# Self-attention setup block: constant rows of the stacked key tile written by full-height copies instead of a clear plus copies, with the setup loads reordered

A Trainium2 kernel in raw Bass, reviewed for correctness before it was run.

## The reference

~~~python
import numpy as np
import jax
import jax.numpy as jnp
def _softmax(x, axis=-1):
    return jax.nn.softmax(x, axis=axis)
def _gelu(x):
    return jax.nn.gelu(x, approximate=True)
def _silu(x):
    return jax.nn.silu(x)
def _sigmoid(x):
    return jax.nn.sigmoid(x)
def _layernorm(x, axis=-1, eps=1e-05):
    m = jnp.mean(x, axis=axis, keepdims=True)
    v = jnp.var(x, axis=axis, keepdims=True)
    return (x - m) / jnp.sqrt(v + eps)
def _scatter_add(tgt, idx, src, axis=0):
    return tgt.at[idx].add(src)
def _segment_sum(src, seg, n):
    return jax.ops.segment_sum(src, seg, n)
kernel_name = 'mk_decoder_postln_d1_seqx_r4_3b5641'
def setup_inputs(seed: int=0):
    np.random.seed(seed)
    _w = jnp.asarray
    def _rec_inputs():
        import jax
        import jax.numpy as jnp
        _rk = jax.random.key(seed)
        x = -0.0002928 + 1 * jax.random.normal(jax.random.fold_in(_rk, 1), (8, 512, 256), jnp.float32)
        _lenS = 512 - jax.random.randint(jax.random.fold_in(_rk, 7), (8,), 0, max(1, 512 // 4) + 1, jnp.int32)
        _lenS2 = 512 - jax.random.randint(jax.random.fold_in(_rk, 8), (8,), 0, max(1, 512 // 4) + 1, jnp.int32)
        _ctx_1024P = jax.random.normal(jax.random.fold_in(_rk, 11), (8, 16, 256), jnp.float32)
        _ctx_1024c = jax.random.dirichlet(jax.random.fold_in(_rk, 511), 0.3 * jnp.ones((16,), jnp.float32), (8, 512))
        _ctx_1024t = jnp.einsum('bsk,bkd->bsd', _ctx_1024c, _ctx_1024P)
        _ctx_1024t = _ctx_1024t * jax.lax.rsqrt(jnp.mean(jnp.square(_ctx_1024t)) + 1e-12) * 0.953939
        ctx_1024 = -1.39393e-06 + 0.999914 * (_ctx_1024t + 0.3 * jax.random.normal(jax.random.fold_in(_rk, 611), (8, 512, 256), jnp.float32))
        return (x, ctx_1024)
    x, ctx_1024 = _rec_inputs()
    def _L0_attn_setup():
        import math
        import jax, jax.numpy as jnp
        import numpy as np
        NUM_BUCKETS = 32
        MAX_DISTANCE = 128
        def relative_position_bucket(relative_position, num_buckets=NUM_BUCKETS, max_distance=MAX_DISTANCE):
            num_buckets = num_buckets // 2
            rel_buckets = (relative_position > 0).astype(jnp.int32) * num_buckets
            rp = jnp.abs(relative_position)
            max_exact = num_buckets // 2
            is_small = rp < max_exact
            rp_large = max_exact + (jnp.log(rp.astype(jnp.float32) / max_exact) / math.log(max_distance / max_exact) * (num_buckets - max_exact)).astype(jnp.int32)
            rp_large = jnp.minimum(rp_large, num_buckets - 1)
            return rel_buckets + jnp.where(is_small, rp, rp_large)
        def compute_bias(q_len, k_len, rel_bias_table):
            ctx = jnp.arange(q_len)[:, None]
            mem = jnp.arange(k_len)[None, :]
            buckets = relative_position_bucket(mem - ctx)
            bias = rel_bias_table[buckets]
            return jnp.transpose(bias, (2, 0, 1))[None]
        key = jax.random.key(seed)
        k1, k2, k3, k4 = jax.random.split(key, 4)
        B, N, E, H = (4, 512, 256, 16)
        x = jax.random.normal(k1, (B, N, E), dtype=jnp.float32)
        w_qkv = jax.random.normal(k2, (3 * E, E), dtype=jnp.float32) * E ** (-0.5)
        w_proj = jax.random.normal(k3, (E, E), dtype=jnp.float32) * E ** (-0.5)
        b_proj = jnp.zeros((E,), dtype=jnp.float32)
        rel_bias_table = jax.random.normal(k4, (NUM_BUCKETS, H), dtype=jnp.float32)
        return {'x': x, 'w_qkv': w_qkv, 'w_proj': w_proj, 'b_proj': b_proj, 'rel_bias_table': rel_bias_table}
    _L0_attn_all = _L0_attn_setup()
    _L0_attn_in = {k: v for k, v in _L0_attn_all.items() if k in ('w_qkv', 'w_proj', 'b_proj', 'rel_bias_table')}
    del _L0_attn_all
    def _L0_xattn_setup():
        import jax, jax.numpy as jnp
        import numpy as np
        H = 16
        key = jax.random.key(seed)
        kq, kk, kv = jax.random.split(key, 3)
        B, S, D = (2, 512, 256)
        Q = jax.random.normal(kq, (B, S, D), dtype=jnp.float32)
        K = jax.random.normal(kk, (B, S, D), dtype=jnp.float32)
        V = jax.random.normal(kv, (B, S, D), dtype=jnp.float32)
        return {'Q': Q, 'K': K, 'V': V}
    _L0_xattn_all = _L0_xattn_setup()
    _L0_xattn_in = {k: v for k, v in _L0_xattn_all.items() if k in ()}
    del _L0_xattn_all
    def _L0_ffn_setup():
        import jax, jax.numpy as jnp
        import numpy as np
        E, D, F = (8, 256, 1024)
        B, S = (4, 512)
        def _layernorm(x, g, b, eps=1e-05):
            mu = jnp.mean(x, axis=-1, keepdims=True)
            var = jnp.var(x, axis=-1, keepdims=True)
            return (x - mu) * jax.lax.rsqrt(var + eps) * g + b
        key = jax.random.key(seed)
        ks = jax.random.split(key, 5)
        return {'input_features': jax.random.normal(ks[0], (B, S, D), jnp.float32), 'centroids': jax.random.normal(ks[1], (E, D), jnp.float32) * 0.1, 'ln_g': jnp.ones((E, D), jnp.float32), 'ln_b': jnp.zeros((E, D), jnp.float32), 'w1': jax.random.normal(ks[2], (E, F, D), jnp.float32) * (1.0 / np.sqrt(D).astype(np.float32)), 'b1': jnp.zeros((E, F), jnp.float32), 'w2': jax.random.normal(ks[3], (E, D, F), jnp.float32) * (1.0 / np.sqrt(F).astype(np.float32)), 'b2': jnp.zeros((E, D), jnp.float32)}
    _L0_ffn_all = _L0_ffn_setup()
    _L0_ffn_in = {k: v for k, v in _L0_ffn_all.items() if k in ('centroids', 'ln_g', 'ln_b', 'w1', 'b1', 'w2', 'b2')}
    del _L0_ffn_all
    return {'x': x, 'ctx_1024': ctx_1024, 'L0_attn_w_qkv': _L0_attn_in['w_qkv'], 'L0_attn_w_proj': _L0_attn_in['w_proj'], 'L0_attn_b_proj': _L0_attn_in['b_proj'], 'L0_attn_rel_bias_table': _L0_attn_in['rel_bias_table'], 'L0_ffn_centroids': _L0_ffn_in['centroids'], 'L0_ffn_ln_g': _L0_ffn_in['ln_g'], 'L0_ffn_ln_b': _L0_ffn_in['ln_b'], 'L0_ffn_w1': _L0_ffn_in['w1'], 'L0_ffn_b1': _L0_ffn_in['b1'], 'L0_ffn_w2': _L0_ffn_in['w2'], 'L0_ffn_b2': _L0_ffn_in['b2']}
def reference(x, ctx_1024, L0_attn_w_qkv, L0_attn_w_proj, L0_attn_b_proj, L0_attn_rel_bias_table, L0_ffn_centroids, L0_ffn_ln_g, L0_ffn_ln_b, L0_ffn_w1, L0_ffn_b1, L0_ffn_w2, L0_ffn_b2):
    import jax
    import jax.numpy as jnp
    def _L0_attn_ref(x, w_qkv, w_proj, b_proj, rel_bias_table):
        import math
        import jax, jax.numpy as jnp
        import numpy as np
        NUM_BUCKETS = 32
        MAX_DISTANCE = 128
        def relative_position_bucket(relative_position, num_buckets=NUM_BUCKETS, max_distance=MAX_DISTANCE):
            num_buckets = num_buckets // 2
            rel_buckets = (relative_position > 0).astype(jnp.int32) * num_buckets
            rp = jnp.abs(relative_position)
            max_exact = num_buckets // 2
            is_small = rp < max_exact
            rp_large = max_exact + (jnp.log(rp.astype(jnp.float32) / max_exact) / math.log(max_distance / max_exact) * (num_buckets - max_exact)).astype(jnp.int32)
            rp_large = jnp.minimum(rp_large, num_buckets - 1)
            return rel_buckets + jnp.where(is_small, rp, rp_large)
        def compute_bias(q_len, k_len, rel_bias_table):
            ctx = jnp.arange(q_len)[:, None]
            mem = jnp.arange(k_len)[None, :]
            buckets = relative_position_bucket(mem - ctx)
            bias = rel_bias_table[buckets]
            return jnp.transpose(bias, (2, 0, 1))[None]
        B, N, C = x.shape
        H = rel_bias_table.shape[1]
        D = C // H
        scale = D ** (-0.5)
        qkv = x @ w_qkv.T
        qkv = qkv.reshape(B, N, 3, H, D)
        q, k, v = (jnp.transpose(qkv, (2, 0, 3, 1, 4))[i] for i in range(3))
        scores = jnp.einsum('bhqd,bhkd->bhqk', q, k) * scale
        scores = scores + compute_bias(N, N, rel_bias_table)
        attn = jax.nn.softmax(scores, axis=-1)
        out = jnp.einsum('bhqk,bhkd->bhqd', attn, v)
        out = jnp.transpose(out, (0, 2, 1, 3)).reshape(B, N, C)
        out = out @ w_proj.T + b_proj
        return out
    def _L0_xattn_ref(Q, K, V):
        import jax, jax.numpy as jnp
        import numpy as np
        H = 16
        B, S, D = Q.shape
        dh = D // H
        q = Q.reshape(B, S, H, dh)
        k = K.reshape(B, S, H, dh)
        v = V.reshape(B, S, H, dh)
        scale = 1.0 / np.float32(np.sqrt(D))
        scores = jnp.einsum('bqhd,bkhd->bhqk', q, k) * scale
        attn = jax.nn.softmax(scores, axis=-1)
        out = jnp.einsum('bhqk,bkhd->bqhd', attn, v)
        return out.reshape(B, S, D)
    def _L0_ffn_ref(input_features, centroids, ln_g, ln_b, w1, b1, w2, b2):
        import jax, jax.numpy as jnp
        import numpy as np
        E, D, F = (8, 256, 1024)
        B, S = (4, 512)
        def _layernorm(x, g, b, eps=1e-05):
            mu = jnp.mean(x, axis=-1, keepdims=True)
            var = jnp.var(x, axis=-1, keepdims=True)
            return (x - mu) * jax.lax.rsqrt(var + eps) * g + b
        Bf, Sf, Df = input_features.shape
        x = input_features.reshape(-1, Df)
        aff = x @ centroids.T
        assign = jnp.argmax(aff, axis=1)
        order = jnp.argsort(assign)
        xs = x[order]
        es = assign[order]
        alpha = jax.nn.sigmoid(jnp.take_along_axis(aff[order], es[:, None], axis=1))
        nE = centroids.shape[0]
        y = jnp.zeros_like(xs)
        for e in range(nE):
            h = _layernorm(xs, ln_g[e], ln_b[e])
            h = jax.nn.relu(h @ w1[e].T + b1[e])
            ye = xs + h @ w2[e].T + b2[e]
            y = y + jnp.where((es == e)[:, None], ye, 0.0)
        out_sorted = alpha * y + (1.0 - alpha) * xs
        inv = jnp.argsort(order)
        return out_sorted[inv].reshape(Bf, Sf, Df)
    x = _layernorm(x + _L0_attn_ref(x, L0_attn_w_qkv, L0_attn_w_proj, L0_attn_b_proj, L0_attn_rel_bias_table), axis=-1)
    x = _layernorm(x + _L0_xattn_ref(x, ctx_1024, ctx_1024), axis=-1)
    x = _layernorm(x + _L0_ffn_ref(x, L0_ffn_centroids, L0_ffn_ln_g, L0_ffn_ln_b, L0_ffn_w1, L0_ffn_b1, L0_ffn_w2, L0_ffn_b2), axis=-1)
    return x
_drawn_inputs = setup_inputs
def setup_inputs(seed=0):
    import zlib
    import numpy as np
    out = dict(_drawn_inputs(seed))
    spreads = {'L0_attn_b_proj': (0.0, 0.1),
     'L0_ffn_ln_g': (1.0, 0.2),
     'L0_ffn_ln_b': (0.0, 0.276),
     'L0_ffn_b1': (0.0, 0.274),
     'L0_ffn_b2': (0.0, 0.1)}
    factors = {}
    for name, (base, spread) in spreads.items():
        noise = np.random.default_rng([zlib.crc32(name.encode()), seed]).standard_normal(out[name].shape)
        drawn = base * np.exp(spread * noise) if base else spread * noise
        out[name] = jnp.asarray(drawn.astype(out[name].dtype))
    for name, factor in factors.items():
        out[name] = (out[name] * factor).astype(out[name].dtype)
    return out
~~~

## The kernel before

This version passed the check below.

Parts that the change does not touch are left out, as marked.

~~~python
import concourse.bass as bass
import numpy as np
from concourse import mybir
from concourse.alu_op_type import AluOpType as ALU
from contextlib import ExitStack
ACT = mybir.ActivationFunctionType
AX = mybir.AxisListType
F32 = mybir.dt.float32
F32R = mybir.dt.float32r
I32 = mybir.dt.int32
BF16 = mybir.dt.bfloat16
U32 = mybir.dt.uint32
B, N, C = 8, 512, 256
H, D = 16, 16
P = 128
NC = N // P
DC = C // P
G = H // 4
PAIRS = G // 2
EPS = 1e-5
E, F = 8, 1024
T_ALL = B * N
TILE = 512
MOST_TILES = T_ALL // TILE + E - 1
TILES = MOST_TILES + 3
LAG = 3
ROW = C + 1
FC = F // P
W_COLS = DC * F
PARAMS = 2 * DC + FC + DC
BUCKETS, MAX_DISTANCE = 32, 128
FAR = 91
REACH = P - 1 + FAR - 1
BAND = P + 2 * (FAR - 1)
SPAN = 2 * REACH + 1
PARTS_ROWS = 3 * D
CONST_ROW = 64
FAR_ROWS = 2 * NC
SHIFT_ROW = CONST_ROW + FAR_ROWS
ROWS = 96
SELF_SCALE = D ** -0.5
SAFE_SCORE, SAFE_BIAS = 40.0, 20.0
CROSS_SCALE = 1.0 / float(np.float32(np.sqrt(C)))
def bucket_of(rel):
    half = BUCKETS // 2
    exact = half // 2
    rp = np.abs(rel)
    large = exact + (np.log(np.maximum(rp, 1).astype(np.float32) / np.float32(exact))
                     / np.float32(np.log(MAX_DISTANCE / exact)) * np.float32(half - exact)).astype(np.int32)
    return (rel > 0) * half + np.where(rp < exact, rp, np.minimum(large, half - 1))
def band_of(c):
    lo, hi = P * c - (FAR - 1), P * c + P + FAR - 1
    return max(lo, 0), min(hi, N), max(-lo, 0)
def wait(eng, s, value, passed=None):
# ... lines 55 to 59 left out
    if passed is not None:
        eng.sem_inc(passed, 1)
def load_cross_slot(sp, scratch, kst, qst, b, g, loaded):
    for dst, name, order in ((kst, "ctx_parts", (0, 1, 0)), (qst, "x1_parts", (0, 0, 1))):
        for r, part in enumerate(order):
            src = scratch[name][bass.ds(b, 1), part, 64 * g:64 * g + 64].rearrange("o (h d) n -> d (o h) n", d=D)
            sp.dma_start(dst[D * r:D * r + D, 4 * g:4 * g + 4, :].bitcast(F32), src).then_inc(loaded, 16)
def self_attention(nc, io, scratch, kst, qst, vals, passed):
    sp_passed, pe_passed, dve_passed, pool_passed = passed
    ctx = ExitStack()
    sb = lambda name, shape, dt=F32: ctx.enter_context(nc.sbuf_tensor(name, shape, dt))
    sem = lambda name: ctx.enter_context(nc.semaphore(name))
    with ctx:
        probs = sb("probs", [P, 2, 4, N])
        vnat = sb("vnat", [P, NC, C])
        strip = sb("strip", [P, H, BAND])
        strip_rows = sb("strip_rows", [P, H, BAND])
        squares = sb("squares", [P, 4, N], BF16)
        norm_sel = sb("norm_sel", [P, 4, P], BF16)
        sides = sb("sides", [P, 2])
        norm_max = sb("norm_max", [P, 1])
        norm_side = sb("norm_side", [P, 2])
        norm_all = sb("norm_all", [P, 2])
        bound = sb("bound", [1, 1])
        table_big = sb("table_big", [BUCKETS, 1])
        general = sb("general", [1, 1], I32)
        maxima = sb("maxima", [P, NC, H])
        w_qkv = sb("w_qkv", [P, DC, 3 * C])
        w_out = sb("w_out", [P, PAIRS, C])
        bias_out = sb("bias_out", [P, C])
        ident = sb("ident", [P, P])
        xT = sb("xT", [P, DC, N])
        xnat = sb("xnat", [P, NC, C])
        xb = sb("xb", [P, NC, C])
        ctxT = sb("ctxT", [P, DC, N])
        ctx_hi = sb("ctx_hi", [P, DC, N], F32R)
        parts = [sb(f"parts{i}", [P, 2, N], F32R) for i in range(2)]
# ... lines 97 to 102 left out
        x1 = sb("x1", [P, NC, C])
        stats = sb("stats", [P, NC, 6])
        mv = sb("mv", [P, NC, 2])
        rstd = sb("rstd", [P, NC])
        veps = sb("veps", [P, NC])
        minus_half = sb("minus_half", [P, NC])
        sc = [ctx.enter_context(nc.psum_tensor(f"sc{i}", [P, N], F32)) for i in range(4)]
        ot = [ctx.enter_context(nc.psum_tensor(f"ot{i}", [P, N], F32)) for i in range(2)]
        ms = [ctx.enter_context(nc.psum_tensor(f"ms{i}", [P, N], F32)) for i in range(2)]
        ld_strip, ld_strip_rows, ld_reverse, flipped, flip_read, rows_read = (sem(n) for n in (
            "ld_strip", "ld_strip_rows", "ld_reverse", "flipped", "flip_read", "rows_read"))
        reverse = x1[:, 0, 0:P]
        flip_banks = (ot[0], ot[1], sc[0], sc[1])
        with ExitStack() as c0:
            s0 = lambda name: c0.enter_context(nc.semaphore(name))
            ld_w, ld_tab, ld_kc, ld_far, ld_x = s0("ld_w"), s0("ld_tab"), s0("ld_kc"), s0("ld_far"), s0("ld_x")
            cleared, rel_mm, rel_sb, far_mm, far_hi, far_lo = (s0(n) for n in (
                "cleared", "rel_mm", "rel_sb", "far_mm", "far_hi", "far_lo"))
            table_read, table_done = s0("table_read"), s0("table_done")
            st_rel, st_far = s0("st_rel"), s0("st_far")
            ld_sel = s0("ld_sel")
            tmp = ExitStack()
            t = lambda name, shape, dt=F32: tmp.enter_context(nc.sbuf_tensor(name, shape, dt))
            with tmp:
                table = probs[0:BUCKETS, 0, 0, 0:H]
                far_tab = probs[0:2, 0, 1, 0:H]
                onehot = probs[0:BUCKETS, 0, 2, 0:SPAN]
                krows = probs[CONST_ROW:ROWS, 0, 3, :]
                onehot_back = probs[0:BUCKETS, 0, 3, 0:SPAN]
                table_abs = probs[0:BUCKETS, 1, 0, 0:1]
                table_max = probs[0:BUCKETS, 1, 0, 1:2]
                far_mask = [onrm[0:2, 0, :], onrm[0:2, 1, :]] + [t[0:2].rearrange("p q f -> p (q f)") for t in (turned, normed)]
                norm_sel_f32 = probs[:, 1, 3, :].rearrange("p (i m) -> p i m", i=4)
                rel_row = xr[0:H, 0:2, :].rearrange("p a b -> p (a b)")[:, 0:SPAN]
                rel_back = xr[0:H, 2:4, :].rearrange("p a b -> p (a b)")[:, 0:SPAN]
                flat = strip_rows[0:H].rearrange("p h j -> p (h j)")
                fhi = flat[:, 0:NC * N].rearrange("p (c n) -> p c n", c=NC)
                flo = flat[:, NC * N:2 * NC * N].rearrange("p (c n) -> p c n", c=NC)
                block = c0.enter_context(nc.Block())
                @block.sync
                def _(sp):
                    sp.dma_start(table, io["table"]).then_inc(ld_tab, 16)
                    sp.dma_start(onehot, io["onehot"]).then_inc(ld_tab, 16)
                    sp.dma_start(onehot_back, io["onehot_back"]).then_inc(ld_tab, 16)
                    sp.dma_start(norm_sel_f32, io["norm_sel"]).then_inc(ld_sel, 16)
                    sp.dma_start(sides[:], io["sides"]).then_inc(ld_w, 16)
                    sp.dma_start(far_tab[0:1], io["table"][BUCKETS - 1:BUCKETS]).then_inc(ld_tab, 16)
                    sp.dma_start(far_tab[1:2], io["table"][BUCKETS // 2 - 1:BUCKETS // 2]).then_inc(ld_tab, 16)
                    for c in range(NC):
                        sp.dma_start(far_mask[c], io["far_mask"][:, c]).then_inc(ld_tab, 16)
                    sp.dma_start(krows, io["krows"]).then_inc(ld_kc, 16)
                    sp.dma_start(reverse, io["reverse"]).then_inc(ld_reverse, 16)
                    sp.dma_start(w_qkv[:], io["w_qkvT"].rearrange("(c p) n -> p c n", p=P)).then_inc(ld_w, 16)
                    sp.dma_start(w_out[:], io["w_projT"].rearrange("g p n -> p g n")).then_inc(ld_w, 16)
                    sp.dma_start(bias_out[:], io["b_proj"].rearrange("(a n) -> a n", a=1).to_broadcast([P, C])).then_inc(ld_w, 16)
                    sp.dma_start(ident[:], io["ident"]).then_inc(ld_w, 16)
                    sp.dma_start(xT[:], io["xT"][0].rearrange("(c p) n -> p c n", p=P)).then_inc(ld_x, 16)
                    sp.dma_start(ctxT[:], io["ctxT"][0].rearrange("(c p) n -> p c n", p=P)).then_inc(ld_x, 16)
                    sp.dma_start(xnat[:], io["x"][0].rearrange("(c p) n -> p c n", p=P)).then_inc(ld_x, 16)
                    sp.wait_ge(rel_sb, 1)
                    sp.dma_start(scratch["rel"][0], rel_row).then_inc(st_rel, 16)
                    sp.dma_start(scratch["rel"][1], rel_back).then_inc(st_rel, 16)
                    sp.wait_ge(st_rel, 32)
                    rel = scratch["rel"]
                    sp.dma_start(strip[:], bass.AP(rel.tensor, 0, [[1, P], [SPAN, H], [1, BAND]])).then_inc(ld_strip, 16)
                    sp.wait_ge(far_hi, 1)
                    sp.wait_ge(far_lo, 1)
                    far = scratch["far"]
                    sp.dma_start(far[:, 0].rearrange("c h n -> h c n"), fhi).then_inc(st_far, 16)
                    sp.dma_start(far[:, 1].rearrange("c h n -> h c n"), flo).then_inc(st_far, 16)
                    sp.wait_ge(st_far, 32)
                    sp.dma_start(strip_rows[:], bass.AP(rel.tensor, H * SPAN, [[1, P], [SPAN, H], [1, BAND]])).then_inc(ld_strip_rows, 16)
                    sp.wait_ge(cleared, 2)
                    sp.dma_start(qst[CONST_ROW:SHIFT_ROW].bitcast(F32), far.rearrange("c s h n -> (c s) h n")).then_inc(ld_far, 16)
                    sp.dma_start(scratch["zero"], qst[ROWS - 2:ROWS, 0:4, :].bitcast(F32)).then_inc(ld_far, 16)
                    sp.wait_ge(ld_far, 32)
                    sp.wait_ge(ld_w, 80)
                    sp.wait_ge(ld_x, 48)
                @block.tensor
                def _(pe):
                    pe.wait_ge(ld_tab, 16 * (5 + NC))
                    nc.tensor.matmul(ms[0][0:H, 0:SPAN], table, onehot, start=True, stop=True)
                    nc.tensor.matmul(ms[1][0:H, 0:SPAN], table, onehot_back, start=True, stop=True).then_inc(rel_mm, 1)
                    for c in range(NC):
                        last = nc.tensor.matmul(sc[c][0:H, :], far_tab, far_mask[c], start=True, stop=True)
                    last.then_inc(far_mm, 1)
                @block.scalar
                def _(act):
                    act.wait_ge(far_mm, 1)
                    for c in range(NC):
                        last = nc.scalar.activation(fhi[:, c, :].bitcast(F32R), sc[c][0:H, :], ACT.Copy, scale=1.0 / SELF_SCALE)
                    last.then_inc(far_hi, 1)
                @block.vector
                def _(dve):
                    dve.wait_ge(rel_mm, 1)
                    nc.vector.tensor_scalar(rel_row, ms[0][0:H, 0:SPAN], 1.0 / SELF_SCALE, None, ALU.mult)
                    nc.vector.tensor_scalar(rel_back, ms[1][0:H, 0:SPAN], 1.0 / SELF_SCALE, None, ALU.mult).then_inc(rel_sb, 1)
                    nc.vector.tensor_reduce(table_abs, table, AX.X, ALU.max, apply_absolute_value=True).then_inc(table_read, 1)
                    nc.vector.memset(kst[0:ROWS].bitcast(F32), 0.0).then_inc(cleared, 1)
                    dve.wait_ge(far_hi, 1)
                    for c in range(NC):
                        last = nc.vector.scalar_tensor_tensor(
                            out=flo[:, c, :].bitcast(F32R), in0=sc[c][0:H, :], scalar=1.0 / SELF_SCALE,
                            in1=fhi[:, c, :], op0=ALU.mult, op1=ALU.subtract)
                    last.then_inc(far_lo, 1)
                    dve.wait_ge(ld_sel, 16)
                    nc.vector.tensor_copy(norm_sel[:], norm_sel_f32)
                    dve.wait_ge(ld_kc, 16)
                    dve.wait_ge(table_done, 1)
                    dve.wait_ge(cleared, 3)
                    for h in range(H):
                        nc.vector.tensor_copy(kst[CONST_ROW:ROWS, h, :], krows)
                    nc.vector.memset(minus_half[:], -0.5)
                @block.gpsimd
                def _(pool):
                    nc.gpsimd.memset(qst[0:ROWS].bitcast(F32), 0.0).then_inc(cleared, 1)
                    nc.gpsimd.memset(vals[:], 1.0).then_inc(cleared, 1)
                    pool.wait_ge(table_read, 1)
                    nc.gpsimd.partition_all_reduce(table_max, table_abs, BUCKETS, bass.bass_isa.ReduceOp.max).then_inc(table_done, 1)
                    pool.wait_ge(table_done, 1)
                    nc.gpsimd.tensor_scalar(table_big[:], table_max, SAFE_BIAS, 1e30, ALU.is_gt, ALU.mult)
        qk_mm, qk_hi, qk_lo, v_mm, v_nat, v_ready = (sem(n) for n in (
            "qk_mm", "qk_hi", "qk_lo", "v_mm", "v_nat", "v_ready"))
        st_parts = [sem("st_q"), sem("st_k")]
        ld_slot = [sem(f"ld_slot{g}") for g in range(G)]
        scored, biased, exped, summed, ot_read, on_ready = (sem(n) for n in (
            "scored", "biased", "exped", "summed", "ot_read", "on_ready"))
        turn1, norm1, norm2 = sem("turn1"), sem("norm1"), sem("norm2")
        out_mm, out_read, have_stat, have_mv, have_rstd, have_x1 = (sem(n) for n in (
            "out_mm", "out_read", "have_stat", "have_mv", "have_rstd", "have_x1"))
        xt_mm, xt_hi, xt_lo = sem("xt_mm"), sem("xt_hi"), sem("xt_lo")
        st_x1, st_xp = sem("st_x1"), [sem("st_xp0"), sem("st_xp1")]
        ld_xT, ld_xnat, xb_ready = sem("ld_xT"), sem("ld_xnat"), sem("xb_ready")
        ld_ctx, ctx_split, st_ctx = sem("ld_ctx"), sem("ctx_split"), sem("st_ctx")
        squared, norm_mm, norm_read, norm_sided, norm_reduced, have_bound, flagged = (sem(n) for n in (
            "squared", "norm_mm", "norm_read", "norm_sided", "norm_reduced", "have_bound", "flagged"))
        shift_hi_ready = sem("shift_hi_ready")
        row_mm, row_max, turned_max, split_max, st_shift, ld_shift = (sem(n) for n in (
            "row_mm", "row_max", "turned_max", "split_max", "st_shift", "ld_shift"))
# ... lines 242 to 244 left out
        SLOT_LOADS = 7 * 16
        ROW_UNITS = H * NC
        pad = xnat[:].rearrange("p c n -> p (c n)")[:, 0:E * T_ALL // P].bitcast(I32)
        shift_hi = turned[0:H].rearrange("p q f -> p (q f)")
        shift_lo = onrm[0:H, PAIRS - 1, :]
        BLOCKS = G * NC
        UNITS = 4 * BLOCKS
# ... lines 252 to 258 left out
        def _(sp):
# ... lines 260 to 265 left out
            def load_slot(b, g):
# ... lines 267 to 269 left out
                for r, part in enumerate((0, 1, 0)):
                    src = qkp[1, part, 64 * g:64 * g + 64].rearrange("(h d) n -> d h n", d=D)
                    sp.dma_start(kst[D * r:D * r + D, 4 * g:4 * g + 4, :].bitcast(F32), src).then_inc(ld_slot[g], 16)
                for r, part in enumerate((0, 0, 1)):
                    src = qkp[0, part, 64 * g:64 * g + 64].rearrange("(h d) n -> d h n", d=D)
                    sp.dma_start(qst[D * r:D * r + D, 4 * g:4 * g + 4, :].bitcast(F32), src).then_inc(ld_slot[g], 16)
                sp.dma_start(qst[SHIFT_ROW:SHIFT_ROW + 2, 4 * g:4 * g + 4, :].bitcast(F32), scratch["zero"]).then_inc(ld_slot[g], 16)
            def put_maxima(b):
                flag = sp.value_load(general[0:1, 0:1], min_val=0, max_val=1)
                with sp.If(flag > 0):
# ... lines 280 to 283 left out
                    for g in range(G):
                        wait(sp, ld_slot[g], SLOT_LOADS * (b + 1), sp_passed)
                    sp.dma_start(qst[SHIFT_ROW:SHIFT_ROW + 2].bitcast(F32), scratch["shift"]).then_inc(ld_shift, 16)
                with sp.Else():
                    sp.sem_inc(st_shift, 32)
                    sp.sem_inc(ld_shift, 16)
            def body(b, before, behind):
                wait(sp, flagged, b + 1, sp_passed)
                put_maxima(b)
                if before:
                    wait(sp, xb_ready, b, sp_passed)
                    sp.dma_start(xnat[:], io["x"][bass.ds(b, 1)].rearrange("o (c p) n -> p (o c) n", p=P)).then_inc(ld_xnat, 16)
                if behind:
                    for i in range(4):
# ... lines 298 to 303 left out
                wait(sp, ctx_split, b + 1, sp_passed)
                for part, src in enumerate((ctx_hi[:].bitcast(F32), ctxT[:])):
                    sp.dma_start(scratch["ctx_parts"][bass.ds(b, 1), part].rearrange("o (c p) n -> p (o c) n", p=P), src).then_inc(st_ctx, 16)
                if behind:
# ... lines 308 to 310 left out
                    wait(sp, st_ctx, 32 * (b + 1), sp_passed)
                    sp.dma_start(ctxT[:], io["ctxT"][bass.ds(b + 1, 1)].rearrange("o (c p) n -> p (o c) n", p=P)).then_inc(ld_ctx, 16)
                if before:
                    for i in (1, 0):
# ... lines 315 to 331 left out
            for g in range(G):
                load_cross_slot(sp, scratch, kst, qst, 0, g, ld_cross)
            sp.wait_ge(have_x1, B)
            sp.dma_start(scratch["x1"][B - 1].rearrange("(c p) n -> p c n", p=P), x1[:]).then_inc(st_x1, 16)
# ... lines 336 to 346 left out
        def _(pe):
            def scores(b, k):
# ... lines 349 to 351 left out
                for j in range(4):
                    h = 4 * g + j
                    wait(pe, exped, UNITS * b + 4 * k + j - 3)
                    nc.tensor.matmul(sc[j][:], kst[0:ROWS, h, P * c:P * c + P], qst[0:ROWS, h, :],
                                     start=True, stop=True).then_inc(scored, 1)
            def weigh(b, k):
# ... lines 358 to 362 left out
                for j in range(4):
                    last = nc.tensor.matmul(ot[g % 2][32 * j:32 * j + 32, :], vals[:, c, 4 * g + j, :],
                                            probs[:, k % 2, j, :], start=(c == 0), stop=(c == NC - 1))
                last.then_inc(summed, 1)
            def project_qk(b, i):
# ... lines 368 to 387 left out
            def project_out(b, t):
# ... lines 389 to 394 left out
                for pair in range(PAIRS):
                    last = nc.tensor.matmul(ms[i][:, C * (t % 2):C * (t % 2) + C], onrm[:, pair, P * t:P * t + P], w_out[:, pair, :],
                                            start=(pair == 0), stop=(pair == PAIRS - 1))
                if t % 2:
                    last.then_inc(out_mm, 1)
            def turn_x1(b, i):
# ... lines 401 to 404 left out
                for t in range(NC):
                    last = nc.tensor.transpose(ms[i][:, P * t:P * t + P], x1[:, t, P * i:P * i + P], ident[:])
                last.then_inc(xt_mm, 1)
            def square_norms(b):
                wait(pe, v_nat, 2 * b + 1)
                pe.wait_ge(squared, 4 * (b + 1))
                for i in range(4):
                    last = nc.tensor.matmul(ms[0][:], norm_sel[:, i, :], squares[:, i, :], start=(i == 0), stop=(i == 3))
                last.then_inc(norm_mm, 1)
            def find_maxima(b):
                flag = pe.value_load(general[0:1, 0:1], min_val=0, max_val=1)
                with pe.If(flag > 0):
# ... lines 417 to 419 left out
                    for h in range(H):
                        for t in range(NC):
                            if h > 0:
                                pe.wait_ge(row_max, ROW_UNITS * b + NC * (h - 1) + t + 1)
                            lo, hi, at = band_of(t)
                            nc.tensor.matmul(sc[t][:], qst[0:ROWS, h, P * t:P * t + P], kst[0:ROWS, h, :], start=True, stop=False)
                            nc.tensor.matmul(sc[t][:, lo:hi], ident[:], strip_rows[:, h, at:at + hi - lo],
                                             start=False, stop=True).then_inc(row_mm, 1)
                    pe.wait_ge(row_max, ROW_UNITS * (b + 1))
                    for t in range(NC):
                        last = nc.tensor.transpose(sc[0][0:H, P * t:P * t + P], maxima[:, t, :], ident[:])
                    last.then_inc(turned_max, 1)
                    pe.wait_ge(split_max, b + 1)
# ... lines 433 to 459 left out
            square_norms(0)
            pe.wait_ge(ld_reverse, 16)
            for n in range(2 * H):
                tile, h = (strip, n) if n < H else (strip_rows, n - H)
# ... lines 464 to 467 left out
                elif n >= 4:
                    pe.wait_ge(flip_read, n - 3)
                nc.tensor.matmul(flip_banks[n % 4][:, 0:BAND], reverse, tile[:, h, :], start=True, stop=True).then_inc(flipped, 1)
            pe.wait_ge(rows_read, H)
            batches(pe, body)
# ... lines 473 to 478 left out
        def _(act):
            def exps(b, k):
                for j in range(4):
                    act.wait_ge(biased, UNITS * b + 4 * k + j + 1)
                    if j == 0:
                        wait(act, summed, BLOCKS * b + k - 1)
                    nc.scalar.activation(probs[:, k % 2, j, :], sc[j][:], ACT.Exp, scale=SELF_SCALE).then_inc(exped, 1)
            def high_qk(b, i):
                act.wait_ge(qk_mm, 4 * b + i + 1)
# ... lines 488 to 520 left out
        def _(dve):
# ... lines 522 to 535 left out
            def divide_sums(b, g):
                dve.wait_ge(norm1, G * b + g + 1)
                half = normed[:, :, D * (g % 2):D * (g % 2) + D]
                nc.vector.tensor_tensor(half, turned[:, :, 0:D], rden[:].rearrange("p (q o) -> p q o", o=1).to_broadcast([P, 4 * NC, D]),
                                        ALU.mult).then_inc(norm2, 1)
            def turn_back(b, pair):
# ... lines 542 to 668 left out
        def _(pool):
# ... lines 670 to 685 left out
            def split_ctx(b):
                wait(pool, ld_ctx, 16 * b, pool_passed)
                wait(pool, st_ctx, 32 * b, pool_passed)
                nc.gpsimd.tensor_copy(ctx_hi[:], ctxT[:]).then_inc(ctx_hi_ready, 1)
                wait(pool, ctx_hi_ready, b + 1, pool_passed)
                nc.gpsimd.tensor_tensor(ctxT[:].bitcast(F32R), ctxT[:], ctx_hi[:].bitcast(F32), ALU.subtract).then_inc(ctx_split, 1)
            def decide(b):
                wait(pool, norm_read, b + 1, pool_passed)
                nc.gpsimd.tensor_scalar(norm_side[:], sides[:], norm_max[:, 0:1], None, ALU.mult).then_inc(norm_sided, 1)
                wait(pool, norm_sided, b + 1, pool_passed)
                nc.gpsimd.partition_all_reduce(norm_all[:], norm_side[:], P, bass.bass_isa.ReduceOp.max).then_inc(norm_reduced, 1)
# ... lines 697 to 721 left out
            pool.wait_ge(scored, UNITS * B)
            nc.gpsimd.memset(qst[CONST_ROW:ROWS].bitcast(F32), 0.0).then_inc(far_cleared, 1)
            pool.wait_ge(far_cleared, 1)
            inverse_deviation(B - 1)
def weight_parts(memory):
    return [memory[:, H // 2 * i:H // 2 * (i + 1), :].rearrange("p (m a) n -> p m (a n)", m=2) for i in range(2)]
def cross_attention(nc, io, scratch, kst, qst, vals, raw0, plan, passed):
    sp_passed, pe_passed, dve_passed, pool_passed = passed
    ctx = ExitStack()
    sb = lambda name, shape, dt=F32: ctx.enter_context(nc.sbuf_tensor("x_" + name, shape, dt))
    sem = lambda name: ctx.enter_context(nc.semaphore("x_" + name))
    with ctx:
# ... lines 734 to 782 left out
        sc = [ctx.enter_context(nc.psum_tensor(f"x_sc{i}", [P, N], F32)) for i in range(4)]
        ot = [ctx.enter_context(nc.psum_tensor(f"x_ot{i}", [P, N], F32)) for i in range(2)]
        ms = [ctx.enter_context(nc.psum_tensor(f"x_ms{i}", [P, N], F32)) for i in range(2)]
        ld_ident, ld_later = sem("ld_ident"), sem("ld_later")
        LATER = 9 * 16
        with ExitStack() as c0:
            s0 = lambda name: c0.enter_context(nc.semaphore("x_" + name))
# ... lines 790 to 793 left out
            def _(sp):
                sp.dma_start(vnat[:], io["ctx"][0].rearrange("(c p) n -> p c n", p=P)).then_inc(ld_v0, 16)
                sp.dma_start(earlier_f32, io["earlier"]).then_inc(ld_earlier, 16)
                sp.dma_start(ident[:], io["ident"]).then_inc(ld_ident, 16)
                sp.dma_start(x1[:], scratch["x1"][0].rearrange("(c p) n -> p c n", p=P)).then_inc(ld_later, 16)
                sp.dma_start(centroids[:], io["centroidsT"].rearrange("(c p) n -> p c n", p=P)).then_inc(ld_later, 16)
# ... lines 800 to 831 left out
        SLOT_LOADS = 7 * 16
        ROW_UNITS = H * NC
        BLOCKS = G * NC
        UNITS = 4 * BLOCKS
        DSTEPS = 4 + NC
# ... lines 837 to 848 left out
        def _(sp):
            def load_slot(b, g):
                wait(sp, scored, UNITS * (b - 1) + 16 * (g + 1), sp_passed)
                load_cross_slot(sp, scratch, kst, qst, b, g, ld_slot[g])
                sp.dma_start(qst[SHIFT_ROW:SHIFT_ROW + 2, 4 * g:4 * g + 4, :].bitcast(F32), scratch["zero"]).then_inc(ld_slot[g], 16)
            def put_maxima(b):
                flag = sp.value_load(general[0:1, 0:1], min_val=0, max_val=1)
                with sp.If(flag > 0):
# ... lines 857 to 860 left out
                    for g in range(G):
                        wait(sp, ld_slot[g], SLOT_LOADS * b, sp_passed)
                    sp.dma_start(qst[SHIFT_ROW:SHIFT_ROW + 2].bitcast(F32), scratch["shift"]).then_inc(ld_shift, 16)
                with sp.Else():
                    sp.sem_inc(st_shift, 32)
# ... lines 866 to 987 left out
        def _(act):
            def exps(b, k):
                for j in range(4):
                    act.wait_ge(scored, UNITS * b + 4 * k + j + 1)
                    if j == 0:
                        wait(act, summed, BLOCKS * b + k - 1)
                    nc.scalar.activation(probs[:, k % 2, j, :], sc[j][:], ACT.Exp, scale=CROSS_SCALE).then_inc(exped, 1)
            def keep_x2T(b, i):
                act.wait_ge(xt_mm, 2 * b + i + 1)
# ... lines 997 to 1235 left out
def expert_ffn(nc, io, scratch, kst, qst, raw0, plan, passed):
    sp_passed, pe_passed, dve_passed, pool_passed = passed
    ctx = ExitStack()
    sb = lambda name, shape, dt=F32: ctx.enter_context(nc.sbuf_tensor("f_" + name, shape, dt))
    sems = []
    def sem(name):
        sems.append(ctx.enter_context(nc.semaphore("f_" + name)))
        return sems[-1]
    two = lambda name, shape, dt=F32: [sb(f"{name}{s}", shape, dt) for s in range(2)]
    with ctx:
        raw = [raw0, sb("raw1", [P, 2, W_COLS])]
        (w_hi0, w_lo0), (w_hi1, w_lo1) = weight_parts(kst), weight_parts(qst)
        w_hi, w_lo = [w_hi0, w_hi1], [w_lo0, w_lo1]
        par = two("par", [P, PARAMS])
# ... lines 1250 to 1267 left out
        minus_half = sb("minus_half", [P, NC])
        ident = sb("ident", [P, P])
        h_ps = [ctx.enter_context(nc.psum_tensor(f"f_h_ps{i}", [P, N], F32)) for i in range(LAG + 1)]
        y_ps = [ctx.enter_context(nc.psum_tensor(f"f_y_ps{i}", [P, N], F32)) for i in range(DC)]
        turn_ps = [ctx.enter_context(nc.psum_tensor(f"f_turn_ps{i}", [P, N], F32)) for i in range(DC)]
        ld_ident = sem("ld_ident")
        ld_get, gathered, ld_put = [sem("ld_get0"), sem("ld_get1")], [sem("gathered0"), sem("gathered1")], sem("ld_put")
        ld_w, ld_par = [sem("ld_w0"), sem("ld_w1")], [sem("ld_par0"), sem("ld_par1")]
        w_hi_ready, w1_lo_ready, w2_lo_ready = sem("w_hi_ready"), sem("w1_lo_ready"), sem("w2_lo_ready")
        st_in, mv_in_ready, veps_in, have_rstd_in, have_xhat, kept = (sem(n) for n in (
# ... lines 1278 to 1311 left out
        def _(sp):
# ... lines 1313 to 1331 left out
            def load_w(i, s):
# ... lines 1333 to 1335 left out
                for m in range(2):
                    sp.dma_start(raw[s][:, m, :], io["w_all"][bass.ds(e, 1), :, m].rearrange("o p n -> (o p) n")).then_inc(ld_w[s], 16)
            def finish(i, s):
                load_put(i - 1)
            load_ids(0, 0, 0)
            load_ids(1, 1, 0)
            sp.dma_start(ident[:], io["ident"]).then_inc(ld_ident, 16)
            sp.dma_start(par[0][:], io["params"][0]).then_inc(ld_par[0], 16)
            sp.wait_ge(gathered[0], 16 * NC)
# ... lines 1345 to 1348 left out
            for s in range(2):
                wait(sp, ld_par[s], 16 * ((count + 2 - s) // 2), sp_passed)
                wait(sp, ld_w[s], 32 * ((count + 1 + s) // 2), sp_passed)
                wait(sp, ld_get[s], 16 * ((count + 3 - s) // 2), sp_passed)
        @block.tensor
        def _(pe):
# ... lines 1355 to 1380 left out
            def turn_in(i):
# ... lines 1382 to 1384 left out
                for d in range(DC):
                    for t in range(NC):
                        last = nc.tensor.transpose(turn_ps[d][:, P * t:P * t + P], xhat[:, t, P * d:P * d + P], ident[:])
                    last.then_inc(in_mm, 1)
            def turn_out(i):
# ... lines 1390 to 1392 left out
                for t in range(NC):
                    for d in range(DC):
                        at = C * (t % 2) + P * d
                        last = nc.tensor.transpose(turn_ps[t // 2][:, at:at + P], y[:, d, P * t:P * t + P], ident[:])
                    if t % 2:
                        last.then_inc(out_mm, 1)
# ... lines 1399 to 1413 left out
        def _(act):
            def split_w(i, s, n, m):
                act.wait_ge(ld_w[s], 32 * (n + s))
                wait(act, y_mm, FC * (i - 1))
                nc.scalar.activation(w_hi[s][:, m, :], raw[s][:, m, :], ACT.Copy).then_inc(w_hi_ready, 1)
# ... lines 1419 to 1576 left out
            gather(0, 0, 0)
            gather(1, 1, 0)
            rstd_of(0, mv_in, mv_in_ready, veps_in, rstd_in, have_xhat, have_rstd_in)
            count = tiles(pool, step, lambda i, s: finish_rows(i - 1))
            for s in range(2):
                wait(pool, gathered[s], 16 * NC * ((count + 3 - s) // 2), pool_passed)
def decoder_layer(nc, io, scratch):
    with ExitStack() as stack:
        passed = [stack.enter_context(nc.semaphore(name + "_passed")) for name in ("sp", "pe", "dve", "pool")]
        plan = stack.enter_context(nc.sbuf_tensor("plan", [1, 3, TILES], I32))
        kst = stack.enter_context(nc.sbuf_tensor("kst", [P, H, N], F32R))
        qst = stack.enter_context(nc.sbuf_tensor("qst", [P, H, N], F32R))
        vals = stack.enter_context(nc.sbuf_tensor("vals", [P, NC, H, 2 * D], F32))
        self_attention(nc, io, scratch, kst, qst, vals, passed)
        raw0 = stack.enter_context(nc.sbuf_tensor("raw0", [P, 2, W_COLS], F32))
        cross_attention(nc, io, scratch, kst, qst, vals, raw0, plan, passed)
        expert_ffn(nc, io, scratch, kst, qst, raw0, plan, passed)
def shape_constants():
    v = np.arange(SPAN)
    onehot = (bucket_of(REACH - v)[None] == np.arange(BUCKETS)[:, None]).astype(np.float32)
    norm_sel = np.zeros((P, 4, P), np.float32)
    for i in range(4):
        norm_sel[np.arange(P), i, 32 * (i % 2) + (H // DC) * (i // 2) + np.arange(P) // D] = 1
    sides = np.zeros((P, 2), np.float32)
    sides[0:H, 0] = 1
    sides[32:32 + H, 1] = 1
    q, c = np.arange(N)[None], np.arange(NC)[:, None]
    krows = np.zeros((ROWS - CONST_ROW, N), np.float32)
    for chunk in range(NC):
        krows[2 * chunk:2 * chunk + 2, P * chunk:P * chunk + P] = 1
    krows[FAR_ROWS:FAR_ROWS + 2] = 1
    number = np.tile(np.arange(E, dtype=np.float32), (P, 1))
    steps = np.tile(np.arange(E, dtype=np.float32) * TILE, (1, E, 1))
    steps[..., 0] = -1
    return dict(
        onehot=onehot, onehot_back=onehot[:, ::-1], norm_sel=norm_sel, sides=sides,
        far_mask=np.stack([q < P * c - (FAR - 1), q >= P * c + P + FAR - 1]).astype(np.float32),
        krows=krows, reverse=np.eye(P, dtype=np.float32)[::-1], ident=np.eye(P, dtype=np.float32),
        earlier=np.triu(np.ones((P, P), np.float32), 1), number=number,
        first_place=number * T_ALL, ids=(np.arange(NC)[None] * P + np.arange(P)[:, None] - N).astype(np.int32),
        steps=steps, tile_no=np.arange(TILES, dtype=np.float32)[None], tri8=np.tril(np.ones((E, E), np.float32))[None])
def lay_out(a):
    w_proj = a["L0_attn_w_proj"].T.reshape(PAIRS, 2, 4, D, C).transpose(0, 2, 1, 3, 4)
    chunks = lambda v: v.reshape(E, -1, P).transpose(0, 2, 1)
    w1 = a["L0_ffn_w1"].transpose(0, 2, 1).reshape(E, DC, P, F).transpose(0, 2, 1, 3).reshape(E, P, W_COLS)
    w2 = a["L0_ffn_w2"].transpose(0, 2, 1).reshape(E, FC, P, C).transpose(0, 2, 1, 3).reshape(E, P, W_COLS)
    return dict(
        x=a["x"], ctx=a["ctx_1024"], xT=a["x"].transpose(0, 2, 1), ctxT=a["ctx_1024"].transpose(0, 2, 1),
        w_qkvT=a["L0_attn_w_qkv"].T, w_projT=w_proj.reshape(PAIRS, P, C), b_proj=a["L0_attn_b_proj"],
        table=a["L0_attn_rel_bias_table"], centroidsT=a["L0_ffn_centroids"].T, w_all=np.stack([w1, w2], axis=2),
        params=np.concatenate([chunks(a[n]) for n in ("L0_ffn_ln_g", "L0_ffn_ln_b", "L0_ffn_b1", "L0_ffn_b2")], axis=2))
SCRATCH = dict(
    rel=[2, H, SPAN], zero=[2, 4, N], shift=[2, H, N], far=[NC, 2, H, N], qk=[2, 2, C, N], x1=[B, N, C],
    x1_parts=[B, 2, C, N], ctx_parts=[B, 2, C, N], x2=[B, N, ROW])
def kernel(**inputs):
    import concourse.bacc as bacc
    from concourse.bass_utils import run_bass_kernel_spmd
    arrays = {**shape_constants(), **lay_out({n: np.asarray(a) for n, a in inputs.items()})}
    arrays = {"in_" + n: np.ascontiguousarray(a) for n, a in arrays.items()}
    nc = bacc.Bacc("TRN2", target_bir_lowering=False, num_devices=1)
    io = {n[3:]: nc.dram_tensor(n, a.shape, mybir.dt.from_np(a.dtype), kind="ExternalInput").ap() for n, a in arrays.items()}
    io["out"] = nc.dram_tensor("out", [B, N, C], F32, kind="ExternalOutput").ap()
    scratch = {n: nc.dram_tensor("s_" + n, shape, F32, kind="Internal").ap() for n, shape in SCRATCH.items()}
    scratch["tokens"] = nc.dram_tensor("s_tokens", [E * T_ALL, 1], I32, kind="Internal").ap()
# ... lines 1641 to 1643 left out
~~~

## The change

The setup block of self-attention should reach the relative-position strip sooner and spend less Vector time. The constant table `krows` grows to all 96 rows with zeros in rows 0 to 63, so 16 copies both clear and fill `kst`, and its separate memset goes away together with the waits that ordered it. `onehot_back` moves to a free part of `probs` to make room. The SP queue issues loads needed early first, stores the zero rows as soon as `qst` is cleared, and defers weights and activations that only the main loop needs.

~~~diff
--- before.py
+++ after.py
@@ -126,10 +126,10 @@
             with tmp:
                 table = probs[0:BUCKETS, 0, 0, 0:H]
                 far_tab = probs[0:2, 0, 1, 0:H]
                 onehot = probs[0:BUCKETS, 0, 2, 0:SPAN]
-                krows = probs[CONST_ROW:ROWS, 0, 3, :]
-                onehot_back = probs[0:BUCKETS, 0, 3, 0:SPAN]
+                krows = probs[0:ROWS, 0, 3, :]
+                onehot_back = probs[0:BUCKETS, 1, 1, 0:SPAN]
                 table_abs = probs[0:BUCKETS, 1, 0, 0:1]
                 table_max = probs[0:BUCKETS, 1, 0, 1:2]
                 far_mask = [onrm[0:2, 0, :], onrm[0:2, 1, :]] + [t[0:2].rearrange("p q f -> p (q f)") for t in (turned, normed)]
                 norm_sel_f32 = probs[:, 1, 3, :].rearrange("p (i m) -> p i m", i=4)
@@ -143,39 +143,40 @@
                 def _(sp):
                     sp.dma_start(table, io["table"]).then_inc(ld_tab, 16)
                     sp.dma_start(onehot, io["onehot"]).then_inc(ld_tab, 16)
                     sp.dma_start(onehot_back, io["onehot_back"]).then_inc(ld_tab, 16)
-                    sp.dma_start(norm_sel_f32, io["norm_sel"]).then_inc(ld_sel, 16)
-                    sp.dma_start(sides[:], io["sides"]).then_inc(ld_w, 16)
                     sp.dma_start(far_tab[0:1], io["table"][BUCKETS - 1:BUCKETS]).then_inc(ld_tab, 16)
                     sp.dma_start(far_tab[1:2], io["table"][BUCKETS // 2 - 1:BUCKETS // 2]).then_inc(ld_tab, 16)
                     for c in range(NC):
                         sp.dma_start(far_mask[c], io["far_mask"][:, c]).then_inc(ld_tab, 16)
                     sp.dma_start(krows, io["krows"]).then_inc(ld_kc, 16)
-                    sp.dma_start(reverse, io["reverse"]).then_inc(ld_reverse, 16)
                     sp.dma_start(w_qkv[:], io["w_qkvT"].rearrange("(c p) n -> p c n", p=P)).then_inc(ld_w, 16)
-                    sp.dma_start(w_out[:], io["w_projT"].rearrange("g p n -> p g n")).then_inc(ld_w, 16)
-                    sp.dma_start(bias_out[:], io["b_proj"].rearrange("(a n) -> a n", a=1).to_broadcast([P, C])).then_inc(ld_w, 16)
-                    sp.dma_start(ident[:], io["ident"]).then_inc(ld_w, 16)
                     sp.dma_start(xT[:], io["xT"][0].rearrange("(c p) n -> p c n", p=P)).then_inc(ld_x, 16)
-                    sp.dma_start(ctxT[:], io["ctxT"][0].rearrange("(c p) n -> p c n", p=P)).then_inc(ld_x, 16)
-                    sp.dma_start(xnat[:], io["x"][0].rearrange("(c p) n -> p c n", p=P)).then_inc(ld_x, 16)
+                    sp.dma_start(norm_sel_f32, io["norm_sel"]).then_inc(ld_sel, 16)
+                    sp.dma_start(sides[:], io["sides"]).then_inc(ld_w, 16)
+                    sp.wait_ge(cleared, 1)
+                    sp.dma_start(scratch["zero"], qst[ROWS - 2:ROWS, 0:4, :].bitcast(F32)).then_inc(ld_far, 16)
                     sp.wait_ge(rel_sb, 1)
                     sp.dma_start(scratch["rel"][0], rel_row).then_inc(st_rel, 16)
                     sp.dma_start(scratch["rel"][1], rel_back).then_inc(st_rel, 16)
                     sp.wait_ge(st_rel, 32)
                     rel = scratch["rel"]
                     sp.dma_start(strip[:], bass.AP(rel.tensor, 0, [[1, P], [SPAN, H], [1, BAND]])).then_inc(ld_strip, 16)
+                    sp.dma_start(reverse, io["reverse"]).then_inc(ld_reverse, 16)
+                    sp.dma_start(w_out[:], io["w_projT"].rearrange("g p n -> p g n")).then_inc(ld_w, 16)
+                    sp.dma_start(bias_out[:], io["b_proj"].rearrange("(a n) -> a n", a=1).to_broadcast([P, C])).then_inc(ld_w, 16)
+                    sp.dma_start(ident[:], io["ident"]).then_inc(ld_w, 16)
+                    sp.dma_start(ctxT[:], io["ctxT"][0].rearrange("(c p) n -> p c n", p=P)).then_inc(ld_x, 16)
+                    sp.dma_start(xnat[:], io["x"][0].rearrange("(c p) n -> p c n", p=P)).then_inc(ld_x, 16)
                     sp.wait_ge(far_hi, 1)
                     sp.wait_ge(far_lo, 1)
                     far = scratch["far"]
                     sp.dma_start(far[:, 0].rearrange("c h n -> h c n"), fhi).then_inc(st_far, 16)
                     sp.dma_start(far[:, 1].rearrange("c h n -> h c n"), flo).then_inc(st_far, 16)
                     sp.wait_ge(st_far, 32)
                     sp.dma_start(strip_rows[:], bass.AP(rel.tensor, H * SPAN, [[1, P], [SPAN, H], [1, BAND]])).then_inc(ld_strip_rows, 16)
-                    sp.wait_ge(cleared, 2)
+                    sp.wait_ge(cleared, 1)
                     sp.dma_start(qst[CONST_ROW:SHIFT_ROW].bitcast(F32), far.rearrange("c s h n -> (c s) h n")).then_inc(ld_far, 16)
-                    sp.dma_start(scratch["zero"], qst[ROWS - 2:ROWS, 0:4, :].bitcast(F32)).then_inc(ld_far, 16)
                     sp.wait_ge(ld_far, 32)
                     sp.wait_ge(ld_w, 80)
                     sp.wait_ge(ld_x, 48)
                 @block.tensor
@@ -197,9 +198,8 @@
                     dve.wait_ge(rel_mm, 1)
                     nc.vector.tensor_scalar(rel_row, ms[0][0:H, 0:SPAN], 1.0 / SELF_SCALE, None, ALU.mult)
                     nc.vector.tensor_scalar(rel_back, ms[1][0:H, 0:SPAN], 1.0 / SELF_SCALE, None, ALU.mult).then_inc(rel_sb, 1)
                     nc.vector.tensor_reduce(table_abs, table, AX.X, ALU.max, apply_absolute_value=True).then_inc(table_read, 1)
-                    nc.vector.memset(kst[0:ROWS].bitcast(F32), 0.0).then_inc(cleared, 1)
                     dve.wait_ge(far_hi, 1)
                     for c in range(NC):
                         last = nc.vector.scalar_tensor_tensor(
                             out=flo[:, c, :].bitcast(F32R), in0=sc[c][0:H, :], scalar=1.0 / SELF_SCALE,
@@ -207,12 +207,10 @@
                     last.then_inc(far_lo, 1)
                     dve.wait_ge(ld_sel, 16)
                     nc.vector.tensor_copy(norm_sel[:], norm_sel_f32)
                     dve.wait_ge(ld_kc, 16)
-                    dve.wait_ge(table_done, 1)
-                    dve.wait_ge(cleared, 3)
                     for h in range(H):
-                        nc.vector.tensor_copy(kst[CONST_ROW:ROWS, h, :], krows)
+                        nc.vector.tensor_copy(kst[0:ROWS, h, :], krows)
                     nc.vector.memset(minus_half[:], -0.5)
                 @block.gpsimd
                 def _(pool):
                     nc.gpsimd.memset(qst[0:ROWS].bitcast(F32), 0.0).then_inc(cleared, 1)
@@ -1600,12 +1598,13 @@
     sides = np.zeros((P, 2), np.float32)
     sides[0:H, 0] = 1
     sides[32:32 + H, 1] = 1
     q, c = np.arange(N)[None], np.arange(NC)[:, None]
-    krows = np.zeros((ROWS - CONST_ROW, N), np.float32)
+    krows = np.zeros((ROWS, N), np.float32)
     for chunk in range(NC):
-        krows[2 * chunk:2 * chunk + 2, P * chunk:P * chunk + P] = 1
-    krows[FAR_ROWS:FAR_ROWS + 2] = 1
+        row = CONST_ROW + 2 * chunk
+        krows[row:row + 2, P * chunk:P * chunk + P] = 1
+    krows[SHIFT_ROW:SHIFT_ROW + 2] = 1
     number = np.tile(np.arange(E, dtype=np.float32), (P, 1))
     steps = np.tile(np.arange(E, dtype=np.float32) * TILE, (1, E, 1))
     steps[..., 0] = -1
     return dict(
~~~

## The check

The check is the build for the chip, then a run in the instruction-level simulator with its race detector on. The run must end, and the outputs must be finite and agree with the reference within bounds. The ways it can end:

A. it passes
B. a data race: two accesses to the same memory (SBUF, PSUM or DRAM) that nothing orders, a PSUM bank conflict among them
C. a semaphore race: a wait that different increments can meet, or an increment or clear that is not ordered with a wait and can change what the wait sees
D. deadlock or hang: instructions wait on each other for ever, whether the build finds the cycle, the simulator stops, or the run times out
E. NaN or inf turns up in an output or on the way
F. wrong values: finite, but they differ from the reference by more than the check allows
G. a read of memory that was never written or still holds another tile's data, or an access out of bounds
H. the build refuses the kernel: no space, an operand or instruction that the hardware rules do not allow, or a check of the builder such as low-precision accumulation
I. the chip stops the program with an error

## The review, before the run

**Aliases inside `probs`.** `krows = probs[0:ROWS, 0, 3, :]` now covers partitions 0 to 95 of slot [0,3], where `onehot_back` used to sit on partitions 0 to 31. `onehot_back` moves to `probs[0:BUCKETS, 1, 1, 0:SPAN]`. SPAN is 2·217+1 = 435, which fits in 512. The other tenants are `table` [0,0], `far_tab` [0,1], `onehot` [0,2], `table_abs` and `table_max` [1,0], and `norm_sel_f32` [1,3]. Nothing else uses [1,1], so no pair overlaps.

**Contents of `kst`.** Each `nc.vector.tensor_copy(kst[0:ROWS, h, :], krows)` writes 96 × 512, and 16 heads cover what the memset covered. The host array has ones at rows 64+2·chunk and the next, so rows 64 to 71. It also has ones at `SHIFT_ROW` = 72 and 73, and zeros elsewhere. The old array put its ones at offsets 0 to 7 and 8 to 9 from row 64, which is identical. Rows 48 to 63, which no slot load writes, still become zero. Zero and one are exact in F32R.

**Removed Vector waits.** `cleared >= 3` ordered the Vector memset before the overlapping copies. With no memset, every byte of `kst` has one writer here, and the copies read only `krows`, guarded by `dve.wait_ge(ld_kc, 16)`. The wait on `table_done` guarded no operand of the copies, since `table_max` lies in [1,0]. Pool still waits on `table_done` itself before it reads `table_max`.

**`cleared`.** It now gets two increments, both from Pool, with `qst` first and `vals` second. `sp.wait_ge(cleared, 1)` therefore means that `qst` is cleared. Both users, the zero store and the far load into `qst`, need only that.

**`vals` memset.** This is the place that deserves the least trust, because nobody waits for the second increment. Pool later runs `partition_all_reduce(...).then_inc(table_done, 1)` and waits for it. In-order completion therefore puts the `vals` memset before that wait, and the block end follows. The kernel already relies on the block end as a barrier: SP alone waits for `ld_w` and `ld_x`, and those semaphores are not available to the next block's engines. The same barrier separates the last increment from any reuse of the semaphore.

**Loads and counts.**
- `ld_tab`: three tables, two far rows and four masks make 9·16 = 144, matching `16 * (5 + NC)`.
- `ld_w`: `w_qkv`, `sides`, `w_out`, `bias_out` and `ident` make 80.
- `ld_x`: `xT`, `ctxT` and `xnat` make 48.
- `ld_far`: the zero store plus the far load make 32, and only the full count is waited on, so their changed order is harmless.
- `ld_reverse` is still waited on by PE before the first flip.

**Zero store.** It reads `qst` rows 94 and 95. The far load writes rows 64 to 71. The partitions are disjoint, and the two were already unordered in the previous version. `scratch["zero"]` is read only in later blocks, after `ld_far >= 32`.

**Deadlock.** SP now stops at `cleared >= 1` before `rel_sb`. Pool's first instruction supplies that and depends on nothing. PE needs only `ld_tab`, whose nine loads are issued earlier. DVE needs `rel_mm`, `far_hi`, `ld_sel` and `ld_kc`; the two loads are issued before SP's first wait. ACT needs only `far_mm`. There is no cycle.

**PSUM and scratch.** The matmuls into `ms` and `sc`, the ACT read before the DVE read through `far_hi`, and the reuse of `strip_rows` after `st_far >= 32` are unchanged. `strip` is still loaded after `st_rel >= 32`.

**Build rules.** Copies over 96 partitions from partition 0 have one input, and the DMA shapes agree at [96, 512]. The remaining risk is a hidden use of the old 32-row `krows`; none is visible, and the cross stage appears to reuse the rows left in `kst`.

Chances: A 92%, B 2%, C 2%, D 1%, E 0.5%, F 1%, G 0.5%, H 0.8%, I 0.2%.
Forecast: A

## The result

The version passed the check.

## Which parts matter

Each of these was run through the same check:

- the change without its part at lines 147 to 148 (from `sp.dma_start(norm_sel_f32, io["norm_sel"]).then_inc(ld_sel, 16)`) of the kernel before: failed with a data race ("RaceCondition: Single-core race (core 0) / WRITE(probs) without proper synchronization with prior op WRITE(probs) that updates ld_sel to 16, but this WRITE only waited on ld_sel >= 0. Both are SDMA packets (numbered per (queue, engine) ring, over the whole run, in the order their producers registered them): prior is packets on HWDGE queue of SP (qSPDynamicHW) engines 0,1,2,3,4,5,6,7,8,9,10,11,12,13,14,15 (#3 on engine 0); current is packets on HWDGE queue of SP (qSPDynamicHW) engines 0,1,2,3,4,5,6,7,8,9,10,11,12,13,14,15 (#14 on engine 0): same ring (eng")
- the change without its part at lines 154 to 168 (from `sp.dma_start(reverse, io["reverse"]).then_inc(ld_reverse, 16)`) of the kernel before: deadlocked ("DeadlockException: Deadlock detected! / simulate(): machine quiescent with 17 timeline(s) still parked — deadlock: /   core 0 I-114: parked on SemWait { wait: SyncWait { sync_type: semaphore, id: 125, ant_name: Some("ld_sel"), wait_mode: sem_ge_imm, wait_value: Some(16), wait_reg: None }, receive_overhead_ns: 7 }")
- the change without its part at lines 175 to 177 (from `sp.wait_ge(cleared, 2)`) of the kernel before: failed with a semaphore race ("SemaphoreRace: SP (I-90) waits for semaphore $113 ld_far >= 32, which can be met by SP (I-67) (incremented it to 16), SP (I-86) (incremented it to 32) and also by SP (I-86) (incremented it to 32), SP (I-87) (incremented it to 48): on hardware the wait may pass after either.")

## Why

The full change passed, so its orderings and counts held in the simulator. The three runs with a part left out concern the moved DMAs. Each fails because a moved line is then present twice or not at all.

**`ld_sel` and the `norm_sel_f32` load.** The change removes this load near the top and adds it after the `xT` load. Without the removal, both copies write the same slot of `probs` and nothing orders them. The tool reported a "WRITE(probs) without proper synchronization with prior op WRITE(probs) that updates ld_sel to 16". Both DMAs sit on the SP queue, which did not count as order. In the full change the load appears once.

**The same load missing.** Without the part from line 154, the load is removed above and never added back. In Vector's code, `dve.wait_ge(ld_sel, 16)` stands after the `far_lo` increment and before the copy into `norm_sel`. No line left in that variant increments `ld_sel`, so the wait has no holder. The tool shows I-114 parked on `ld_sel` at 16. By count, that variant also leaves `ld_w` at 64 against 80 and `ld_far` at 16 against 32. The tool text as printed does not show those waits.

**`ld_far`.** The zero store now comes early, behind `sp.wait_ge(cleared, 1)`, and the far load comes later. Together they make 32, the full count that `sp.wait_ge(ld_far, 32)` asks for. Without the part at line 175 the old zero store stays as well and the total becomes 48. Then 32 can be met by different increments, which is the reported race. Two DMAs sharing a semaphore are harmless here because the wait asks for their sum and they touch different rows of `qst`.

**`cleared`.** With the Vector memset gone, both increments come from Pool, `qst` first. A wait for 1 therefore means that `qst` is clear, and the zero store and the far load need only that. Had `dve.wait_ge(cleared, 3)` been kept, the total of 2 could never meet it (counted, not run).

**`probs` aliases.** `krows` now spans partitions 0 to 95 of slot [0,3], and `onehot_back` moved to [1,1]. The other named tenants are [0,0], [0,1], [0,2], [1,0] and [1,3]. Left in place, `onehot_back` would have shared partitions 0 to 31 with `krows`, giving two unordered writes of `probs` of the kind the first run reported (not run).

**`kst`.** Sixteen copies of `kst[0:ROWS, h, :]` write everything the memset cleared. The host table has ones only in rows 64 to 73. Slot loads fill rows 0 to 47, and `scores` reads `kst[0:ROWS, ...]`, so rows 48 to 63 need a writer. Dropping the memset while copying only from `CONST_ROW` would have left them unwritten (not run). One writer per byte in this block also removes the need for a Vector-to-Vector wait.

**Not settled.** No run isolates the alias move, the wider copies or the dropped waits. No line printed waits for the `vals` memset's increment. That write is ordered before later use by Pool's own order with its wait on `table_done` and the end of the block, or by lines left out. How much time the change saves is not shown.

## On a chip

The pass does not show the chip's DMA timing, but the printed setup block does not lean on queue order: the Trainium skill's page "DMA: Bandwidth & Descriptors" says two DMAs on one queue are not ordered and only the full semaphore count means the data landed, and that block waits for full sums. That `cleared` at 1 means `qst` is clear rests on the code's order and on the GPSIMD page's rule that an instruction completes only when all eight cores are done. Nothing shown is a run on a chip.

## The review in hindsight

The forecast of A was right. Three steps carried it. The recount of four load semaphores (144, 80, 48, 32) covers the surplus `ld_far` increment that the third partial run exposed. `ld_sel` is not in that recount; the deadlock step, which says that its load is issued before SP's first wait, covers the missing increment of the second. The check that "no pair overlaps" in `probs` rules out two tenants of one slot; the first run's fault, one load issued twice, is of another kind, though the doubled `sides` load beside it would show in the recount as 96 for `ld_w`.

The remark that only the full `ld_far` count is waited on, so that "their changed order is harmless", was exact. The third run shows what happens once that sum is no longer the total.

For `vals` the review said that nobody waits for the second increment, and relied on "In-order completion" before Pool's wait on `table_done` and on the block end. It did mark this as the place of least trust. No partial run tests it, so the pass agrees with the argument without isolating it.

## What to carry to other kernels

When loads are moved within an issue queue, check that each moved line appears exactly once, then recount every semaphore it increments against every wait. A duplicate gave a data race in one run and a semaphore race in another, and a missing load gave a deadlock. The queue does not order the completion of two DMAs on it, so unless the second is issued behind a wait for the first, check that a wait on a semaphore they share asks for the sum that includes both increments; a smaller count then does not say which data has landed.
